# A change to a kernel

A Trainium2 kernel in raw Bass. Each change is traced through the code before it is run; then its result is given, and at the end why.

## The inputs

The reference program's inputs, by name, type and shape:

~~~text
x: float32 [64, 32, 512]
itok_B_8_3872: int32 [64]
L0_cond_log_dt: float32 [32]
L0_cond_C: float32 [32, 64, 2]
L0_cond_log_A_real: float32 [32, 64]
L0_cond_A_imag: float32 [32, 64]
L0_cond_D: float32 [32]
L0_ffn_w_gate: float32 [1376, 512]
L0_ffn_w_up: float32 [1376, 512]
L0_ffn_w_down: float32 [512, 1376]
L0_ffn_s_gate: float32 [1]
L0_ffn_s_up: float32 [1]
L0_ffn_s_down: float32 [1]
~~~

## The kernel

This version passes the check below.

~~~python
from contextlib import ExitStack
import concourse.bass as bass
from concourse import mybir
P = 128
ALU = mybir.AluOpType
ACT = mybir.ActivationFunctionType
AX = mybir.AxisListType
BF16 = mybir.dt.bfloat16
F32 = mybir.dt.float32
I32 = mybir.dt.int32
ROUND = 1.5 * 2.0 ** 23
EPS = 1e-5
SQRT7 = 7.0 ** 0.5
LOG2E = 1.4426950408889634
LN2_HI, LN2_LO = 0.693145751953125, 1.42860677e-06
TWO_PI = (6.28125, 0.0019352436065673828, 6.3618434e-08)
HALF_PI = 1.5707963267948966
def adaln_ffn(nc, x, length, log_dt, C, log_A_real, A_imag, Dskip,
              w_gate, w_up, w_down, s_gate, s_up, s_down, out):
    B, H, L = x.shape
    N = log_A_real.shape[1]
    I = w_gate.shape[0]
    assert B * 2 == P and L == 4 * P and N * 2 == P and w_gate.shape[1] == L
    T = B * H // P
    KB = L // P
    IB = -(-I // P)
    IR = I - (IB - 1) * P
    HG = H // 2
    JB = 32
    JA = L // JB
    CH = [(0, 416), (416, 512), (928, I - 928)]
    NC = len(CH)
    IG = -(-IB // 2)
    SPLIT = 6
    IT_SPLIT = 6
    k_back = nc.dram_tensor("k_back", [H, L + P], F32, kind="Internal")
    with ExitStack() as ctx:
        def sb(name, shape, dt=F32):
            return ctx.enter_context(nc.sbuf_tensor(name, shape, dt))
        def psum(name):
            return ctx.enter_context(nc.psum_tensor(name, [P, 512], F32))
        def sem(name):
            return ctx.enter_context(nc.semaphore(name))
        gate_ps = [psum("gate_ps0"), psum("gate_ps1")]
        up_ps = [psum("up_ps0"), psum("up_ps1")]
        tr_act_ps = psum("tr_act_ps")
        tr_dve_ps = psum("tr_dve_ps")
        conv_ps = psum("conv_ps")
        down_ps = psum("down_ps")
        wt_ps = [up_ps[0], up_ps[1], gate_ps[0], gate_ps[1]]
        DOWN_ACT, DOWN_DVE = (0, 2, 4, 5), (1, 3)
        def down_bank(g):
            return conv_ps if g in DOWN_DVE else down_ps
        ident = sb("ident", [P, P])
        ident_bf = sb("ident_bf", [P, P], BF16)
        averaging = sb("averaging", [P, P])
        zeros = sb("zeros", [HG, P])
        round_col = sb("round_col", [P, 1])
        unround_col = sb("unround_col", [P, 1])
        steps = sb("steps", [P, L])
        par_in = sb("par_in", [HG, 5, 2, N])
        c_in = sb("c_in", [HG, 2, N, 2])
        ldt_in = sb("ldt_in", [HG, 2])
        par = sb("par", [P, 5, HG])
        ex = sb("ex", [P, 2, HG])
        ek = sb("ek", [P, 2 * HG])
        er = sb("er", [P, 2 * HG])
        eq = sb("eq", [P, 2 * HG])
        ei = sb("ei", [P, 2 * HG], I32)
        es = sb("es", [P, 2 * HG], I32)
        em = sb("em", [P, 2 * HG])
        avec = sb("avec", [P, 2, HG])
        inv_a2 = sb("inv_a2", [P, 3, HG])
        dta = sb("dta", [P, 2, 2, HG])
        tk = sb("tk", [P, 2 * HG])
        tr = sb("tr", [P, 2 * HG])
        trig = sb("trig", [P, 2, 2 * HG])
        tz = sb("tz", [P, 2, 2 * HG])
        tq = sb("tq", [P, 2, 2 * HG])
        tw = sb("tw", [P, 2 * HG])
        cs = sb("cs", [P, 2, HG])
        c1 = sb("c1", [P, 2, HG])
        c2 = sb("c2", [P, 2, HG])
        f = sb("f", [P, 2, 2 * HG, JB + 1])
        ka = sb("ka", [P, 2, HG, JA])
        kb1 = sb("kb1", [P, HG, JB])
        d_sel = sb("d_sel", [P, JA])
        d_row = sb("d_row", [P, HG, JB])
        d_in = sb("d_in", [P, HG])
        k_sb = sb("k_sb", [3 * 32, HG, JB])
        raw = [sb("raw_gate", [P, IB, L]), sb("raw_up", [P, IB, L]), sb("raw_down", [P, KB, I])]
        tern = [sb("tern_gate", [P, IB, L], BF16), sb("tern_up", [P, IB, L], BF16),
                sb("tern_down", [P, KB, I], BF16)]
        gate_t = sb("gate_t", [P, KB, I], BF16)
        up_t = sb("up_t", [P, KB, I], BF16)
        down_t = sb("down_t", [P, IB, L], BF16)
        wsum = sb("wsum", [P, 3, 2])
        weps = sb("weps", [P, 3])
        winv = sb("winv", [P, 3])
        scl = sb("scl", [P, 3])
        wscale = sb("wscale", [P, 3])
        wscale_dn = sb("wscale_dn", [P, 1])
        len_i = sb("len_i", [P, 1], I32)
        lens = sb("lens", [P, 1])
        x_in = [sb(f"x_in{p}", [P, L]) for p in range(2)]
        x_res = [sb(f"x_res{p}", [P, L]) for p in range(2)]
        toep = [sb(f"toep{p}", [P, 2, L]) for p in range(2)]
        x_t = sb("x_t", [P, KB, P])
        y = sb("y", [P, L])
        y_r = sb("y_r", [P, L])
        y_q = sb("y_q", [P, L], BF16)
        ysum = [sb(f"ysum{p}", [P, 1]) for p in range(2)]
        ybe = sb("ybe", [P, 1])
        yinv = sb("yinv", [P, 1])
        yscale = sb("yscale", [P, 1])
        beta = [sb(f"beta{p}", [P, 1]) for p in range(2)]
        gu_scale = [sb(f"gu_scale{p}", [P, 2]) for p in range(2)]
        q_t = [sb(f"q_t{p}", [P, KB, P], BF16) for p in range(2)]
        g2 = [sb(f"g2_{p}", [P, 512]) for p in range(2)]
        inter = sb("inter", [P, I])
        imax = sb("imax", [P, NC])
        gamma = sb("gamma", [P, 1])
        gam127 = sb("gam127", [P, 1])
        iscale = sb("iscale", [P, 1])
        oscale = [sb(f"oscale{p}", [P, 1]) for p in range(2)]
        inter_q = sb("inter_q", [P, I], BF16)
        i_t = sb("i_t", [P, IB, P], BF16)
        o_sb = [sb(f"o_sb{p}", [P, L]) for p in range(2)]
        pt = [inter[:, i * HG * JB // 2:(i + 1) * HG * JB // 2] for i in range(4)]
        steps_i = o_sb[0][:].bitcast(I32)
        par_loaded = sem("par_loaded")
        d_loaded = sem("d_loaded")
        rest_loaded = sem("rest_loaded")
        w_loaded = [[sem(f"w_loaded{m}{i}") for i in range(2)] for m in range(3)]
        x_loaded = [sem(f"x_loaded{p}") for p in range(2)]
        res_loaded = [sem(f"res_loaded{p}") for p in range(2)]
        toep_loaded = [sem(f"toep_loaded{p}") for p in range(2)]
        stored = [sem(f"stored{p}") for p in range(2)]
        k_zeroed = sem("k_zeroed")
        k_stored = [sem(f"k_stored{i}") for i in range(3)]
        pool_step = sem("pool_step")
        cs_inputs = sem("cs_inputs")
        cs_ready = sem("cs_ready")
        pool_consts = sem("pool_consts")
        dve_consts = sem("dve_consts")
        dve_step = sem("dve_step")
        zeros_ready = sem("zeros_ready")
        par_packed = sem("par_packed")
        ident_ready = sem("ident_ready")
        par_turned = sem("par_turned")
        par_copied = sem("par_copied")
        tables_ready = sem("tables_ready")
        k_summed = sem("k_summed")
        k_ready = sem("k_ready")
        w_summed = sem("w_summed")
        w_mean_ps = sem("w_mean_ps")
        winv_ready = sem("winv_ready")
        w_rounded = sem("w_rounded")
        w_tern = [[sem(f"w_tern{m}{i}") for i in range(2)] for m in range(3)]
        w_turned = sem("w_turned")
        w_copied = sem("w_copied")
        down_turned = sem("down_turned")
        down_act_copied = sem("down_act_copied")
        down_dve_copied = sem("down_dve_copied")
        xt_turned = sem("xt_turned")
        xt_copied = sem("xt_copied")
        conv_done = sem("conv_done")
        y_masked = sem("y_masked")
        y_summed = sem("y_summed")
        yscale_ready = sem("yscale_ready")
        y_rounded = sem("y_rounded")
        y_quant = sem("y_quant")
        q_turned = sem("q_turned")
        q_copied = sem("q_copied")
        gu_done = sem("gu_done")
        relu_done = sem("relu_done")
        g2_ready = sem("g2_ready")
        inter_ready = sem("inter_ready")
        inter_quant = sem("inter_quant")
        last_quant = sem("last_quant")
        it_turned = sem("it_turned")
        it_act_copied = sem("it_act_copied")
        it_dve_copied = sem("it_dve_copied")
        down_done = sem("down_done")
        out_ready = sem("out_ready")
        def wait(eng, s, v):
            if not isinstance(v, int) or v > 0:
                eng.wait_ge(s, v)
        def weight_part(m, i):
            first, n = (SPLIT * P, I) if m == 2 else (SPLIT, IB)
            cut = slice(0, first) if i == 0 else slice(first, n)
            return (slice(None), slice(None), cut) if m == 2 else (slice(None), cut, slice(None))
        def in_dram(t, tile, half):
            return t[:, bass.ds(2 * tile + half, 1), :].rearrange("b h s -> b (h s)")
        def half_rows(half):
            return slice(half * B, (half + 1) * B)
        LOOP0, LOOP1 = 2, T - 2
        def iterations(eng, body, last=T):
            for m in range(LOOP0):
                body(m, m // 2, m % 2, m)
            with eng.Fori(LOOP0 // 2, LOOP1 // 2) as i:
                for p in range(2):
                    body(2 * i + p, i, p, None)
            for m in range(LOOP1, last + 1):
                body(m, m // 2, m % 2, m)
        def down_blocks(g):
            c, bank = 2 * g, down_bank(g)[:].bitcast(BF16)
            if c < IB - 1:
                return down_t[:, c:c + 2, :], bank.rearrange("p (c o) -> p c o", c=2)
            return down_t[0:IR, c, :], bank[0:IR, 0:L]
        PAR_LOADS, REST_LOADS = 5, 5
        K_EARLY = 4
        K_PARTS = [(0, 0, K_EARLY), (0, K_EARLY, HG), (1, 0, HG)]
        block = ctx.enter_context(nc.Block())
        @block.sync
        def _(sp):
            for dst, src in (
                (par_in[:, 0], log_A_real.rearrange("(g h) n -> h g n", g=2)),
                (par_in[:, 1], A_imag.rearrange("(g h) n -> h g n", g=2)),
                (c_in[:].rearrange("h g n c -> h g (n c)"), C.rearrange("(g h) n c -> h g (n c)", g=2)),
            ):
                sp.dma_start(dst, src).then_inc(par_loaded, 16)
            def load_x(tile, p):
                for half in range(2):
                    sp.dma_start(x_in[p][half_rows(half), :], in_dram(x, tile, half)).then_inc(x_loaded[p], 16)
            def load_inner(m, w):
                full = w[0:(IB - 1) * P, :].rearrange("(c p) k -> p c k", p=P)
                sp.dma_start(raw[m][:, 0:SPLIT, :], full[:, 0:SPLIT, :]).then_inc(w_loaded[m][0], 16)
                sp.dma_start(raw[m][:, SPLIT:IB - 1, :], full[:, SPLIT:, :]).then_inc(w_loaded[m][1], 16)
                sp.dma_start(raw[m][0:IR, IB - 1, :], w[(IB - 1) * P:I, :]).then_inc(w_loaded[m][1], 16)
            load_inner(0, w_gate)
            load_inner(1, w_up)
            load_x(0, 0)
            load_x(1, 1)
            down_rows = w_down.rearrange("(c p) i -> p c i", p=P)
            for i in range(2):
                s = weight_part(2, i)
                sp.dma_start(raw[2][s], down_rows[s]).then_inc(w_loaded[2][i], 16)
            sp.wait_ge(zeros_ready, 1)
            for g in range(2):
                heads = k_back.ap()[g * HG:(g + 1) * HG]
                sp.dma_start(heads[:, L:L + P], zeros[:]).then_inc(k_zeroed, 16)
            def load_toep(tile, p):
                src = bass.AP(k_back, (2 * tile) * (L + P), [[1, P], [L + P, 2], [1, L]])
                sp.dma_start(toep[p][:], src).then_inc(toep_loaded[p], 16)
            def store_k(i):
                g, h0, h1 = K_PARTS[i]
                sp.wait_ge(k_ready, i + 1)
                dst = k_back.ap()[g * HG + h0:g * HG + h1, 0:L].rearrange("h (a b) -> a h b", b=JB)
                sp.dma_start(dst, k_sb[32 * i:32 * i + JA, h0:h1, :]).then_inc(k_stored[i], 16)
            store_k(0)
            sp.wait_ge(k_zeroed, 32)
            sp.wait_ge(k_stored[0], 16)
            load_toep(0, 0)
            load_toep(1, 1)
            store_k(1)
            store_k(2)
            sp.wait_ge(k_stored[1], 16)
            sp.wait_ge(k_stored[2], 16)
            def body(m, j, p, k):
                n = m + 2
                if k is None or k < T - 2:
                    sp.wait_ge(xt_turned, n - 1)
                    load_x(n, p)
                    sp.wait_ge(conv_done, n - 1)
                    load_toep(n, p)
                if k is None or k >= 2:
                    sp.wait_ge(out_ready, m - 1)
                    for half in range(2):
                        sp.dma_start(in_dram(out, m - 2, half), o_sb[p][half_rows(half), :]).then_inc(stored[p], 16)
                if k is None or k < T:
                    for half in range(2):
                        sp.dma_start(x_res[p][half_rows(half), :], in_dram(x, m, half)).then_inc(res_loaded[p], 16)
            iterations(sp, body, T + 1)
            for p in range(2):
                sp.wait_ge(stored[p], 32 * (T // 2))
        @block.gpsimd
        def _(pool):
            nc.gpsimd.memset(ident[:], 0.0).then_inc(pool_consts, 1)
            nc.gpsimd.iota(steps_i, pattern=[[1, L]], base=0, channel_multiplier=0).then_inc(pool_consts, 1)
            pool.wait_ge(pool_consts, 1)
            nc.gpsimd.affine_select(out=ident[:], in_=ident[:], compare_op=ALU.not_equal, fill=1.0, base=0,
                                    pattern=[[-1, P]], channel_multiplier=1).then_inc(pool_consts, 1)
            for dst, src in (
                (len_i[0:B], length.rearrange("(b a) -> b a", a=1)),
                (len_i[B:P], length.rearrange("(b a) -> b a", a=1)),
                (scl[:, 0:1], bass.AP(s_gate.tensor, 0, [[0, P], [1, 1]])),
                (scl[:, 1:2], bass.AP(s_up.tensor, 0, [[0, P], [1, 1]])),
                (scl[:, 2:3], bass.AP(s_down.tensor, 0, [[0, P], [1, 1]])),
            ):
                pool.dma_start(dst, src).then_inc(rest_loaded, 16)
            def weight_round(m, i):
                pool.wait_ge(winv_ready, m + 1)
                s = weight_part(m, i)
                nc.gpsimd.tensor_scalar(raw[m][s], raw[m][s], winv[:, m:m + 1], ROUND,
                                        ALU.mult, ALU.add).then_inc(w_rounded, 1)
            steps_done = [0]
            def step(ins):
                ins.then_inc(pool_step, 1)
                steps_done[0] += 1
                pool.wait_ge(pool_step, steps_done[0])
            def both(a):
                return a.broadcast_to([P, 2, HG])
            tt = nc.gpsimd.tensor_tensor
            pool.wait_ge(cs_inputs, 1)
            w = f[:, :, 0:HG, 1]
            tt(c1[:], w, both(par[:, 2:3]), ALU.mult)
            step(tt(c2[:], w, both(par[:, 3:4]), ALU.mult))
            tt(cs[:, 0], c1[:, 0], c2[:, 1], ALU.subtract)
            step(tt(cs[:, 1], c1[:, 1], c2[:, 0], ALU.add))
            tt(c1[:], cs[:], both(avec[:, 0:1]), ALU.mult)
            step(tt(c2[:], cs[:], both(avec[:, 1:2]), ALU.mult))
            tt(cs[:, 0], c1[:, 0], c2[:, 1], ALU.add)
            step(tt(cs[:, 1], c1[:, 1], c2[:, 0], ALU.subtract))
            tt(cs[:], cs[:], both(inv_a2[:, 2:3]), ALU.mult).then_inc(cs_ready, 1)
            for m in range(2):
                for i in range(2):
                    weight_round(m, i)
            weight_round(2, 0)
            pool.wait_ge(w_rounded, 5)
            s = weight_part(2, 0)
            nc.gpsimd.tensor_scalar(tern[2][s], raw[2][s], 1.0, -ROUND, ALU.mult, ALU.add).then_inc(w_tern[2][0], 1)
        @block.tensor
        def _(pe):
            pe.wait_ge(pool_consts, 3)
            pe.wait_ge(par_packed, 1)
            for i in range(5):
                mm = pe.transpose(tr_act_ps[:, i * HG:(i + 1) * HG],
                                  par_in[:, i].rearrange("h g n -> h (g n)"), ident[0:HG, 0:HG])
            mm.then_inc(par_turned, 1)
            def mean(m):
                pe.wait_ge(w_summed, 2 * (m + 1))
                wait(pe, winv_ready, m)
                for i in range(2):
                    mm = pe.matmul(down_ps[:, m:m + 1], averaging[:], wsum[:, m, i:i + 1],
                                   start=(i == 0), stop=(i == 1))
                mm.then_inc(w_mean_ps, 1)
            def xt(n, j, p):
                pe.wait_ge(x_loaded[p], 32 * (j + 1))
                wait(pe, xt_copied, n)
                wait(pe, it_act_copied, n - 2)
                for i in range(KB):
                    mm = pe.transpose(tr_act_ps[:, i * P:(i + 1) * P], x_in[p][:, i * P:(i + 1) * P], ident[:])
                mm.then_inc(xt_turned, 1)
            def conv(n, j, p):
                pe.wait_ge(xt_copied, n + 1)
                pe.wait_ge(toep_loaded[p], 16 * (j + 1))
                wait(pe, y_masked, n)
                for i in range(KB):
                    for half in range(2):
                        mm = pe.matmul(conv_ps[half * B:(half + 1) * B, 0:L - i * P],
                                       x_t[:, i, half * B:(half + 1) * B], toep[p][:, half, i * P:L],
                                       start=(i == 0), stop=(i == KB - 1))
                mm.then_inc(conv_done, 1)
            def qt(n):
                pe.wait_ge(y_quant, n + 1)
                wait(pe, q_copied, n)
                wait(pe, it_dve_copied, n - 1)
                for i in range(KB):
                    mm = pe.transpose(tr_dve_ps[:, i * P // 2:(i + 1) * P // 2].bitcast(BF16),
                                      y_q[:, i * P:(i + 1) * P], ident_bf[:])
                mm.then_inc(q_turned, 1)
            def turn_inner(m, g0, groups):
                for g in groups:
                    k = g0 + g
                    pe.wait_ge(w_tern[m][0 if 2 * g + 2 <= SPLIT else 1], 1)
                    wait(pe, w_copied, k - 3)
                    bank = wt_ps[k % 4][:].bitcast(BF16).rearrange("p (k c) -> p k c", k=KB)
                    for c in range(2 * g, min(2 * g + 2, IB)):
                        r = P if c < IB - 1 else IR
                        o = (c - 2 * g) * P
                        for i in range(KB):
                            mm = pe.transpose(bank[:, i, o:o + r], tern[m][0:r, c, i * P:(i + 1) * P],
                                              ident_bf[0:r, 0:r])
                    mm.then_inc(w_turned, 1)
            def turn_down(g):
                pe.wait_ge(w_tern[2][0 if 2 * g + 2 <= SPLIT else 1], 1)
                if g in DOWN_DVE:
                    pe.wait_ge(y_masked, 2)
                    wait(pe, down_dve_copied, DOWN_DVE.index(g))
                else:
                    wait(pe, down_act_copied, DOWN_ACT.index(g))
                bank = down_bank(g)[:].bitcast(BF16).rearrange("p (c o) -> p c o", c=2)
                for c in range(2 * g, min(2 * g + 2, IB)):
                    r = P if c < IB - 1 else IR
                    for i in range(KB):
                        mm = pe.transpose(bank[0:r, c - 2 * g, i * P:(i + 1) * P],
                                          tern[2][:, i, c * P:c * P + r], ident_bf[:])
                mm.then_inc(down_turned, 1)
            def keep_clock(n):
                for _ in range(n):
                    pe.matmul(conv_ps[:], ident_bf[:], steps[:, 0:L // 2].bitcast(BF16), start=True, stop=True)
            mean(0)
            pe.wait_ge(ident_ready, 1)
            pe.wait_ge(par_copied, 1)
            xt(0, 0, 0)
            mean(1)
            keep_clock(5)
            turn_inner(0, 0, range(3))
            pe.wait_ge(tables_ready, 1)
            def k_head(i, h):
                g = K_PARTS[i][0]
                one, rows_g = slice(g * N, g * N + 1), slice(g * N, (g + 1) * N)
                dst = tr_dve_ps[32 * i:32 * i + JA, h * JB:(h + 1) * JB]
                pe.matmul(dst, d_sel[one, :], d_row[one, h], start=True, stop=False)
                pe.matmul(dst, ka[rows_g, 0, h], kb1[rows_g, h], start=False, stop=False)
                return pe.matmul(dst, ka[rows_g, 1, h], f[rows_g, 1, h, 0:JB], start=False, stop=True)
            for h in range(K_EARLY):
                mm = k_head(0, h)
            mm.then_inc(k_summed, 1)
            for h in range(HG):
                k_head(2, h)
                if h >= K_EARLY:
                    mm = k_head(1, h)
            mm.then_inc(k_summed, 1)
            turn_inner(0, 0, range(3, IG))
            keep_clock(3)
            turn_inner(1, IG, range(0, 2))
            keep_clock(3)
            conv(0, 0, 0)
            mean(2)
            xt(1, 0, 1)
            turn_inner(1, IG, range(2, IG))
            conv(1, 0, 1)
            pe.wait_ge(k_ready, 3)
            qt(0)
            pe.wait_ge(w_copied, 2 * IG)
            def products(m, p, c):
                c0, cn = CH[c]
                bank = (NC * p + c) % 2
                pe.wait_ge(q_copied, m + 1)
                wait(pe, relu_done, NC * m + c - 1)
                wait(pe, inter_ready, NC * m + c - 1)
                for i in range(KB):
                    pe.matmul(gate_ps[bank][:, 0:cn], q_t[p][:, i, :], gate_t[:, i, c0:c0 + cn],
                              start=(i == 0), stop=(i == KB - 1))
                    mm = pe.matmul(up_ps[bank][:, 0:cn], q_t[p][:, i, :], up_t[:, i, c0:c0 + cn],
                                   start=(i == 0), stop=(i == KB - 1))
                mm.then_inc(gu_done, 1)
            def turn_inter(m, k):
                if k == T:
                    pe.wait_ge(y_masked, T)
                    keep_clock(8)
                    pe.wait_ge(last_quant, 1)
                else:
                    pe.wait_ge(inter_quant, m)
                pe.wait_ge(xt_copied, m + 2 if k is None else min(k + 2, T))
                for c in range(IT_SPLIT):
                    mm = pe.transpose(tr_act_ps[:, c * P // 2:(c + 1) * P // 2].bitcast(BF16),
                                      inter_q[:, c * P:(c + 1) * P], ident_bf[:])
                mm.then_inc(it_turned, 1)
                if k == T:
                    pe.wait_ge(inter_quant, m)
                pe.wait_ge(q_copied, m + 1 if k is None else min(k + 1, T))
                for c in range(IT_SPLIT, IB):
                    r = P if c < IB - 1 else IR
                    o = (c - IT_SPLIT) * P // 2
                    mm = pe.transpose(tr_dve_ps[0:r, o:o + P // 2].bitcast(BF16),
                                      inter_q[:, c * P:c * P + r], ident_bf[:])
                mm.then_inc(it_turned, 1)
            def down(m, k):
                pe.wait_ge(it_act_copied, m)
                if k == 1:
                    pe.wait_ge(down_act_copied, len(DOWN_ACT))
                    pe.wait_ge(down_dve_copied, len(DOWN_DVE))
                wait(pe, out_ready, m - 1)
                for c in range(IB):
                    if c == IT_SPLIT:
                        pe.wait_ge(it_dve_copied, m)
                    r = P if c < IB - 1 else IR
                    mm = pe.matmul(down_ps[:], i_t[0:r, c, :], down_t[0:r, c, :],
                                   start=(c == 0), stop=(c == IB - 1))
                mm.then_inc(down_done, 1)
            def body(m, j, p, k):
                if k is None or k < T:
                    products(m, p, 0)
                if k is None or k >= 1:
                    turn_inter(m, k)
                if k == 0:
                    turn_down(0)
                if k is None or k < T:
                    products(m, p, 1)
                    if k == 0:
                        turn_down(1)
                    products(m, p, 2)
                    if k == 0:
                        turn_down(2)
                if k is None or k < T - 2:
                    xt(m + 2, j + 1, p)
                if k == 0:
                    turn_down(3)
                if k is None or k >= 1:
                    down(m, k)
                if k is None or k < T - 1:
                    qt(m + 1)
                if k == 0:
                    turn_down(4)
                    pe.wait_ge(down_dve_copied, 2)
                if k is None or k < T - 2:
                    conv(m + 2, j + 1, p)
                if k == 0:
                    turn_down(5)
            iterations(pe, body)
        @block.scalar
        def _(act):
            def part(tensors, m, i):
                return tensors[m][weight_part(m, i)]
            def weight_sum(m, i):
                act.wait_ge(w_loaded[m][i], 16 if m == 2 or i == 0 else 32)
                nc.scalar.activation(part(tern, m, i), part(raw, m, i), ACT.Abs,
                                     accum_out=wsum[:, m, i:i + 1]).then_inc(w_summed, 1)
            def weight_tern(m, i):
                act.wait_ge(w_rounded, 2 * m + i + 1)
                nc.scalar.activation(part(tern, m, i), part(raw, m, i), ACT.Sign,
                                     bias=unround_col[:]).then_inc(w_tern[m][i], 1)
            def down_copy(g):
                act.wait_ge(down_turned, g + 1)
                dst, src = down_blocks(g)
                nc.scalar.activation(dst, src, ACT.Sign).then_inc(down_act_copied, 1)
            def xt_copy(n):
                act.wait_ge(xt_turned, n + 1)
                nc.scalar.copy(x_t[:].rearrange("p k t -> p (k t)"), tr_act_ps[:]).then_inc(xt_copied, 1)
            def y_sum(n, p):
                act.wait_ge(y_masked, n + 1)
                nc.scalar.activation(y_r[:], y[:], ACT.Abs, accum_out=ysum[p][:]).then_inc(y_summed, 1)
            def y_round(n):
                act.wait_ge(yscale_ready, n + 1)
                nc.scalar.activation(y_r[:], y[:], ACT.Identity, bias=round_col[:],
                                     scale=yscale[:]).then_inc(y_rounded, 1)
            for g in range(2):
                act.dma_start(ldt_in[:, g:g + 1],
                              log_dt[g * HG:(g + 1) * HG].rearrange("(h a) -> h a", a=1)).then_inc(par_loaded, 16)
            for g in range(2):
                act.dma_start(d_in[g * N:g * N + 1],
                              Dskip[g * HG:(g + 1) * HG].rearrange("(a h) -> a h", a=1)).then_inc(d_loaded, 16)
            act.wait_ge(dve_consts, 1)
            weight_sum(0, 0)
            weight_sum(0, 1)
            weight_sum(1, 0)
            weight_sum(1, 1)
            weight_tern(0, 0)
            weight_tern(0, 1)
            xt_copy(0)
            weight_tern(1, 0)
            weight_sum(2, 0)
            weight_sum(2, 1)
            xt_copy(1)
            y_sum(0, 0)
            y_round(0)
            def body(m, j, p, k):
                def relu_square(c):
                    cn = CH[c][1]
                    bank = (NC * p + c) % 2
                    act.wait_ge(gu_done, NC * m + c + 1)
                    wait(act, inter_ready, NC * m + c - 1)
                    nc.scalar.activation(g2[bank][:, 0:cn], gate_ps[bank][:, 0:cn], ACT.Relu,
                                         scale=gu_scale[p][:, 0:1]).then_inc(relu_done, 1)
                    act.wait_ge(relu_done, NC * m + c + 1)
                    nc.scalar.activation(g2[bank][:, 0:cn], g2[bank][:, 0:cn],
                                         ACT.Square).then_inc(g2_ready, 1)
                if k == 1:
                    down_copy(5)
                if k is None or k < T:
                    act.wait_ge(yscale_ready, m + 1)
                    relu_square(0)
                if k is None or k < T - 1:
                    y_sum(m + 1, 1 - p)
                if k == 0:
                    down_copy(0)
                if k is None or k >= 1:
                    act.wait_ge(it_turned, 2 * m - 1)
                    nc.scalar.copy(i_t[:, 0:IT_SPLIT, :].rearrange("p c t -> p (c t)"),
                                   tr_act_ps[:, 0:IT_SPLIT * P // 2].bitcast(BF16)).then_inc(it_act_copied, 1)
                if k is None or k < T:
                    relu_square(1)
                if k is None or k < T - 1:
                    y_round(m + 1)
                if k is None or k < T:
                    relu_square(2)
                if k == 0:
                    down_copy(2)
                if k is None or k < T - 2:
                    xt_copy(m + 2)
                if k == 0:
                    down_copy(4)
            iterations(act, body)
        @block.vector
        def _(dve):
            v = nc.vector
            count = [0]
            def mark(ins):
                ins.then_inc(dve_step, 1)
                count[0] += 1
                return count[0]
            def after(n):
                dve.wait_ge(dve_step, n)
            def step(ins):
                after(mark(ins))
            v.memset(f[:, :, :, 0], 0.0)
            v.memset(round_col[:], ROUND)
            v.memset(unround_col[:], -ROUND)
            for m in range(2):
                v.memset(raw[m][IR:P, IB - 1, :], 0.0)
            v.memset(averaging[:], 1.0 / (I * L)).then_inc(dve_consts, 1)
            v.memset(zeros[:], 0.0).then_inc(zeros_ready, 1)
            v.memset(d_sel[:, 0:JA - 1], 0.0)
            v.memset(d_sel[:, JA - 1:JA], 1.0)
            v.memset(d_row[:], 0.0)
            dve.wait_ge(pool_consts, 3)
            v.tensor_copy(steps[:], steps_i)
            v.tensor_copy(ident_bf[:], ident[:]).then_inc(ident_ready, 1)
            dve.wait_ge(par_loaded, 16 * PAR_LOADS)
            v.tensor_copy(par_in[:, 2], c_in[:, :, :, 0])
            v.tensor_copy(par_in[:, 3], c_in[:, :, :, 1])
            v.tensor_copy(par_in[:, 4], ldt_in[:].rearrange("h (g a) -> h g a", a=1).broadcast_to([HG, 2, N])
                          ).then_inc(par_packed, 1)
            dve.wait_ge(par_turned, 1)
            v.tensor_copy(par[:].rearrange("p i h -> p (i h)"), tr_act_ps[:, 0:5 * HG]).then_inc(par_copied, 1)
            dve.wait_ge(par_copied, 1)
            FACT = [1.0]
            for d in range(1, 8):
                FACT.append(FACT[-1] * d)
            arg = par[:, 0:5:4]
            two = [t[:].rearrange("p (i h) -> p i h", i=2) for t in (ek, er, eq, ei, es)]
            k, r, q, i, s = two
            step(v.tensor_scalar(k, arg, LOG2E, ROUND, ALU.mult, ALU.add))
            step(v.tensor_scalar(k, k, ROUND, -127.0, ALU.subtract, ALU.max))
            step(v.scalar_tensor_tensor(out=r, in0=k, scalar=-LN2_HI, in1=arg, op0=ALU.mult, op1=ALU.add))
            n = mark(v.scalar_tensor_tensor(out=r, in0=k, scalar=-LN2_LO, in1=r, op0=ALU.mult, op1=ALU.add))
            ni = mark(v.tensor_scalar(i, k, 128.0, 127.0, ALU.min, ALU.add))
            after(n)
            n = mark(v.tensor_scalar(q, r, 1.0 / FACT[7], None, ALU.mult))
            after(ni)
            v.tensor_scalar(s, i, 23, None, ALU.logical_shift_left)
            for d in range(6, 0, -1):
                after(n)
                n = mark(v.scalar_tensor_tensor(out=q, in0=q, scalar=1.0 / FACT[d], in1=r,
                                                op0=ALU.add, op1=ALU.mult))
            after(n)
            step(v.scalar_tensor_tensor(out=ex[:], in0=q, scalar=1.0, in1=s.bitcast(F32),
                                        op0=ALU.add, op1=ALU.mult))
            v.tensor_scalar(avec[:, 0], ex[:, 0], -1.0, None, ALU.mult)
            v.tensor_copy(avec[:, 1], par[:, 1])
            v.scalar_tensor_tensor(out=dta[:, 0, 0], in0=ex[:, 0], scalar=-1.0, in1=ex[:, 1],
                                   op0=ALU.mult, op1=ALU.mult)
            v.tensor_tensor(dta[:, 1, 0], par[:, 1], ex[:, 1], ALU.mult)
            v.scalar_tensor_tensor(out=dta[:, 0, 1], in0=ex[:, 0], scalar=-float(JB), in1=ex[:, 1],
                                   op0=ALU.mult, op1=ALU.mult)
            step(v.scalar_tensor_tensor(out=dta[:, 1, 1], in0=par[:, 1], scalar=float(JB), in1=ex[:, 1],
                                        op0=ALU.mult, op1=ALU.mult))
            re, im = (dta[:, i].rearrange("p t h -> p (t h)") for i in range(2))
            half, rest = trig[:, 0], trig[:, 1]
            e = mark(v.tensor_scalar(ek[:], re, LOG2E, ROUND, ALU.mult, ALU.add))
            t = mark(v.tensor_scalar(tk[:], im, 0.15915494309189535, ROUND, ALU.mult, ALU.add))
            after(e)
            e = mark(v.tensor_scalar(ek[:], ek[:], ROUND, -127.0, ALU.subtract, ALU.max))
            after(t)
            t = mark(v.tensor_scalar(tk[:], tk[:], ROUND, None, ALU.subtract))
            after(e)
            e = mark(v.scalar_tensor_tensor(out=er[:], in0=ek[:], scalar=-LN2_HI, in1=re, op0=ALU.mult, op1=ALU.add))
            after(t)
            t = mark(v.scalar_tensor_tensor(out=tr[:], in0=tk[:], scalar=-TWO_PI[0], in1=im,
                                            op0=ALU.mult, op1=ALU.add))
            after(e)
            e = mark(v.scalar_tensor_tensor(out=er[:], in0=ek[:], scalar=-LN2_LO, in1=er[:],
                                            op0=ALU.mult, op1=ALU.add))
            after(t)
            t = mark(v.scalar_tensor_tensor(out=tr[:], in0=tk[:], scalar=-TWO_PI[1], in1=tr[:],
                                            op0=ALU.mult, op1=ALU.add))
            ni = mark(v.tensor_scalar(ei[:], ek[:], 128.0, 127.0, ALU.min, ALU.add))
            after(t)
            t = mark(v.scalar_tensor_tensor(out=tr[:], in0=tk[:], scalar=-TWO_PI[2], in1=tr[:],
                                            op0=ALU.mult, op1=ALU.add))
            e = mark(v.tensor_scalar(eq[:], er[:], 1.0 / FACT[7], None, ALU.mult))
            after(t)
            t = mark(v.tensor_scalar(half, tr[:], 0.5, None, ALU.mult))
            v.tensor_scalar(es[:], ei[:], 23, None, ALU.logical_shift_left)
            after(t)
            t = mark(v.scalar_tensor_tensor(out=rest, in0=half, scalar=-1.0, in1=half, op0=ALU.mult, op1=ALU.min))
            e = mark(v.scalar_tensor_tensor(out=eq[:], in0=eq[:], scalar=1.0 / FACT[6], in1=er[:],
                                            op0=ALU.add, op1=ALU.mult))
            after(t)
            t = mark(v.tensor_scalar(rest, rest, HALF_PI, None, ALU.add))
            after(e)
            e = mark(v.scalar_tensor_tensor(out=eq[:], in0=eq[:], scalar=1.0 / FACT[5], in1=er[:],
                                            op0=ALU.add, op1=ALU.mult))
            after(t)
            t = mark(v.tensor_tensor(tz[:], trig[:], trig[:], ALU.mult))
            coef = [1.0]
            for d in range(1, 8):
                coef.append(-coef[-1] / ((2 * d) * (2 * d + 1)))
            after(e)
            e = mark(v.scalar_tensor_tensor(out=eq[:], in0=eq[:], scalar=1.0 / FACT[4], in1=er[:],
                                            op0=ALU.add, op1=ALU.mult))
            after(t)
            t = mark(v.tensor_scalar(tq[:], tz[:], coef[7], None, ALU.mult))
            for d in range(6, 0, -1):
                if d > 3:
                    after(e)
                    e = mark(v.scalar_tensor_tensor(out=eq[:], in0=eq[:], scalar=1.0 / FACT[d - 3], in1=er[:],
                                                    op0=ALU.add, op1=ALU.mult))
                elif d == 3:
                    after(e)
                    e = mark(v.tensor_scalar(em[:], es[:].bitcast(F32), -1.0, None, ALU.add))
                    mark(v.tensor_tensor(eq[:], eq[:], es[:].bitcast(F32), ALU.mult))
                    e = mark(v.tensor_tensor(inv_a2[:, 0:2], avec[:], avec[:], ALU.mult))
                elif d == 2:
                    after(e)
                    v.tensor_tensor(em[:], em[:], eq[:], ALU.add)
                    e = mark(v.tensor_tensor(inv_a2[:, 2], inv_a2[:, 0], inv_a2[:, 1], ALU.add))
                else:
                    after(e)
                    e = mark(v.tensor_scalar(inv_a2[:, 2], inv_a2[:, 2], 0.5, None, ALU.mult))
                after(t)
                t = mark(v.scalar_tensor_tensor(out=tq[:], in0=tq[:], scalar=coef[d], in1=tz[:],
                                                op0=ALU.add, op1=ALU.mult))
            after(e)
            v.reciprocal(inv_a2[:, 2], inv_a2[:, 2])
            after(t)
            step(v.scalar_tensor_tensor(out=trig[:], in0=tq[:], scalar=1.0, in1=trig[:], op0=ALU.add, op1=ALU.mult))
            v.scalar_tensor_tensor(out=tz[:, 0], in0=trig[:, 0], scalar=-2.0, in1=trig[:, 0],
                                   op0=ALU.mult, op1=ALU.mult)
            step(v.scalar_tensor_tensor(out=tz[:, 1], in0=trig[:, 0], scalar=2.0, in1=trig[:, 1],
                                        op0=ALU.mult, op1=ALU.mult))
            step(v.scalar_tensor_tensor(out=tw[:], in0=tz[:, 0], scalar=1.0, in1=em[:], op0=ALU.add, op1=ALU.mult))
            v.tensor_tensor(f[:, 0, :, 1], tw[:], tz[:, 0], ALU.add)
            v.scalar_tensor_tensor(out=f[:, 1, :, 1], in0=em[:], scalar=1.0, in1=tz[:, 1],
                                   op0=ALU.add, op1=ALU.mult).then_inc(cs_inputs, 1)
            dve.wait_ge(cs_inputs, 1)
            def double(k, n, heads):
                fr, fi = f[:, 0, 0:heads, 1:n + 1], f[:, 1, 0:heads, 1:n + 1]
                gr, gi = (f[:, c, 0:heads, k:k + 1].broadcast_to([P, heads, n]) for c in range(2))
                ts = [t[:, 0:heads * n].rearrange("p (h j) -> p h j", h=heads) for t in pt]
                v.scalar_tensor_tensor(out=ts[0], in0=fr, scalar=1.0, in1=gr, op0=ALU.add, op1=ALU.mult)
                v.tensor_tensor(ts[1], fi, gi, ALU.mult)
                v.scalar_tensor_tensor(out=ts[2], in0=fr, scalar=1.0, in1=gi, op0=ALU.add, op1=ALU.mult)
                n1 = mark(v.scalar_tensor_tensor(out=ts[3], in0=gr, scalar=1.0, in1=fi, op0=ALU.add, op1=ALU.mult))
                after(n1)
                n2 = mark(v.tensor_tensor(ts[0], ts[0], ts[1], ALU.subtract))
                v.tensor_tensor(f[:, 1, 0:heads, k + 1:k + n + 1], ts[2], ts[3], ALU.add)
                after(n2)
                step(v.tensor_tensor(f[:, 0, 0:heads, k + 1:k + n + 1], ts[0], fr, ALU.add))
            def weight_mean(m):
                dve.wait_ge(w_mean_ps, m + 1)
                v.tensor_copy(wscale[:, m:m + 1], down_ps[:, m:m + 1])
                step(v.tensor_scalar(weps[:, m:m + 1], down_ps[:, m:m + 1], EPS, None, ALU.add))
                v.reciprocal(winv[:, m:m + 1], weps[:, m:m + 1]).then_inc(winv_ready, 1)
            k = 1
            while k < JB:
                double(k, k, 2 * HG if k < JA else HG)
                k *= 2
                if k == 8:
                    weight_mean(0)
                if k == JB:
                    weight_mean(1)
            dve.wait_ge(cs_ready, 1)
            csr, csi = (cs[:, c].rearrange("p (h a) -> p h a", a=1).broadcast_to([P, HG, JA]) for c in range(2))
            ar, ai = f[:, 0, HG:2 * HG, 0:JA], f[:, 1, HG:2 * HG, 0:JA]
            ts = [t.rearrange("p (h a) -> p h a", h=HG) for t in pt]
            v.scalar_tensor_tensor(out=ts[0], in0=ar, scalar=1.0, in1=csr, op0=ALU.add, op1=ALU.mult)
            v.tensor_tensor(ts[1], ai, csi, ALU.mult)
            v.scalar_tensor_tensor(out=ts[2], in0=ar, scalar=1.0, in1=csi, op0=ALU.add, op1=ALU.mult)
            v.tensor_tensor(ts[3], ai, csr, ALU.mult)
            dve.wait_ge(d_loaded, 32)
            for g in range(2):
                v.tensor_copy(d_row[g * N:g * N + 1, :, 0], d_in[g * N:g * N + 1, :])
            step(v.tensor_scalar(kb1[:], f[:, 0, 0:HG, 0:JB], 1.0, None, ALU.add))
            v.tensor_tensor(ka[:, 0, :, ::-1], ts[0], ts[1], ALU.subtract)
            v.scalar_tensor_tensor(out=ka[:, 1, :, ::-1], in0=ts[2], scalar=-1.0, in1=ts[3],
                                   op0=ALU.mult, op1=ALU.subtract).then_inc(tables_ready, 1)
            def weight_copy(m, g):
                k = m * IG + g
                dve.wait_ge(w_turned, k + 1)
                c0, c1 = 2 * g * P, min((2 * g + 2) * P, I)
                bank = wt_ps[k % 4][:].bitcast(BF16).rearrange("p (k c) -> p k c", k=KB)
                v.tensor_scalar((gate_t, up_t)[m][:, :, c0:c1], bank[:, :, 0:c1 - c0], 1.0, None,
                                ALU.min).then_inc(w_copied, 1)
            def down_copy(g):
                dve.wait_ge(down_turned, g + 1)
                dst, src = down_blocks(g)
                v.tensor_scalar(dst, src, -1.0, 1.0, ALU.max, ALU.min).then_inc(down_dve_copied, 1)
            def y_mask(n):
                dve.wait_ge(conv_done, n + 1)
                v.scalar_tensor_tensor(out=y[:], in0=steps[:], scalar=lens[:], in1=conv_ps[:, ::-1],
                                       op0=ALU.is_lt, op1=ALU.mult).then_inc(y_masked, 1)
            def y_scale(n, p, step):
                dve.wait_ge(y_summed, n + 1)
                v.tensor_scalar(beta[p][:], ysum[p][:], 1.0 / L, None, ALU.mult)
                step(v.tensor_scalar(ybe[:], ysum[p][:], 1.0 / L, EPS, ALU.mult, ALU.add))
                step(v.reciprocal(yinv[:], ybe[:]))
                v.tensor_scalar(gu_scale[p][:], wscale[:, 0:2], beta[p][:], None, ALU.mult)
                v.tensor_scalar(yscale[:], yinv[:], SQRT7, None, ALU.mult).then_inc(yscale_ready, 1)
            def y_quantise(n):
                dve.wait_ge(y_rounded, n + 1)
                v.tensor_scalar(y_q[:], y_r[:], ROUND, -8.0, ALU.subtract, ALU.max).then_inc(y_quant, 1)
            def q_copy(n, p):
                dve.wait_ge(q_turned, n + 1)
                v.tensor_scalar(q_t[p][:].rearrange("p k t -> p (k t)"), tr_dve_ps[:, 0:L // 2].bitcast(BF16),
                                7.0, None, ALU.min).then_inc(q_copied, 1)
            def k_copy(i):
                g, h0, h1 = K_PARTS[i]
                dve.wait_ge(k_summed, min(i, 1) + 1)
                rows_i = slice(32 * i, 32 * i + JA)
                bank = tr_dve_ps[rows_i, :].rearrange("a (h b) -> a h b", b=JB)
                v.tensor_copy(k_sb[rows_i, h0:h1, :], bank[:, h0:h1, ::-1]).then_inc(k_ready, 1)
            weight_copy(0, 0)
            weight_copy(0, 1)
            k_copy(0)
            weight_copy(0, 2)
            dve.wait_ge(rest_loaded, 16 * REST_LOADS)
            v.tensor_copy(lens[:], len_i[:])
            step(v.tensor_tensor(wscale[:, 0:2], wscale[:, 0:2], scl[:, 0:2], ALU.mult))
            k_copy(1)
            k_copy(2)
            dve.wait_ge(w_rounded, 4)
            s = weight_part(1, 1)
            v.tensor_scalar(tern[1][s], raw[1][s], ROUND, -1.0, ALU.subtract, ALU.max).then_inc(w_tern[1][1], 1)
            for g in range(3, IG):
                weight_copy(0, g)
            for g in range(2):
                weight_copy(1, g)
            y_mask(0)
            weight_mean(2)
            dve.wait_ge(winv_ready, 3)
            v.scalar_tensor_tensor(out=wscale_dn[:], in0=wscale[:, 2:3], scalar=1.0 / 127.0,
                                   in1=scl[:, 2:3], op0=ALU.mult, op1=ALU.mult)
            weight_copy(1, 2)
            y_scale(0, 0, step)
            weight_copy(1, 3)
            weight_copy(1, 4)
            y_quantise(0)
            weight_copy(1, 5)
            q_copy(0, 0)
            y_mask(1)
            s = weight_part(2, 1)
            step(v.tensor_scalar(raw[2][s], raw[2][s], winv[:, 2:3], ROUND, ALU.mult, ALU.add))
            v.tensor_scalar(tern[2][s], raw[2][s], ROUND, None, ALU.subtract).then_inc(w_tern[2][1], 1)
            STEPS = 7
            BEFORE = [count[0]]
            def body(m, j, p, k):
                done = [0]
                def step(ins):
                    ins.then_inc(dve_step, 1)
                    done[0] += 1
                    dve.wait_ge(dve_step, BEFORE[0] + done[0] if k is not None
                                else BEFORE[0] + STEPS * (m - LOOP0) + done[0])
                def gated(c):
                    c0, cn = CH[c]
                    bank = (NC * p + c) % 2
                    dve.wait_ge(g2_ready, NC * m + c + 1)
                    v.scalar_tensor_tensor(out=inter[:, c0:c0 + cn], in0=up_ps[bank][:, 0:cn],
                                           scalar=gu_scale[p][:, 1:2], in1=g2[bank][:, 0:cn],
                                           op0=ALU.mult, op1=ALU.mult).then_inc(inter_ready, 1)
                    dve.wait_ge(inter_ready, NC * m + c + 1)
                    return v.tensor_reduce(imax[:, c:c + 1], inter[:, c0:c0 + cn], AX.X, ALU.max,
                                           apply_absolute_value=True)
                if k is None or 1 <= k < T:
                    dve.wait_ge(inter_quant, m)
                if k is None or k < T:
                    gated(0)
                if k is None or k < T - 1:
                    y_scale(m + 1, 1 - p, step)
                if k is None or k >= 1:
                    dve.wait_ge(it_turned, 2 * m)
                    nb = IB - 1 - IT_SPLIT
                    v.tensor_copy(i_t[:, IT_SPLIT:IB - 1, :].rearrange("p c t -> p (c t)"),
                                  tr_dve_ps[:, 0:nb * P // 2].bitcast(BF16))
                    v.tensor_copy(i_t[0:IR, IB - 1, :], tr_dve_ps[0:IR, nb * P // 2:(nb + 1) * P // 2].bitcast(BF16)
                                  ).then_inc(it_dve_copied, 1)
                if k is None or k < T:
                    gated(1)
                if k == 0:
                    down_copy(1)
                if k is None or k < T - 1:
                    y_quantise(m + 1)
                if k == 0:
                    down_copy(3)
                if k is None or k < T:
                    step(gated(2))
                if k is None or k < T - 1:
                    q_copy(m + 1, 1 - p)
                if k is None or k < T:
                    step(v.tensor_reduce(gamma[:], imax[:], AX.X, ALU.max))
                    v.tensor_scalar(oscale[p][:], gamma[:], wscale_dn[:], None, ALU.mult)
                    step(v.tensor_scalar(gam127[:], gamma[:], EPS, 1.0 / 127.0, ALU.add, ALU.mult))
                    step(v.reciprocal(iscale[:], gam127[:]))
                    if k != T - 1:
                        step(v.tensor_scalar(inter[:], inter[:], iscale[:], ROUND, ALU.mult, ALU.add))
                        v.tensor_scalar(inter_q[:], inter[:], ROUND, None, ALU.subtract).then_inc(inter_quant, 1)
                    else:
                        for cut, ready in ((slice(0, IT_SPLIT * P), last_quant), (slice(IT_SPLIT * P, I), inter_quant)):
                            step(v.tensor_scalar(inter[:, cut], inter[:, cut], iscale[:], ROUND, ALU.mult, ALU.add))
                            v.tensor_scalar(inter_q[:, cut], inter[:, cut], ROUND, None,
                                            ALU.subtract).then_inc(ready, 1)
                if k is None or k >= 1:
                    dve.wait_ge(down_done, m)
                    before = (m - 1) // 2 if k is not None else (j - 1 + p)
                    dve.wait_ge(res_loaded[1 - p], 32 * (before + 1))
                    if k is None or before > 0:
                        dve.wait_ge(stored[1 - p], 32 * before)
                    v.scalar_tensor_tensor(out=o_sb[1 - p][:], in0=down_ps[:], scalar=oscale[1 - p][:],
                                           in1=x_res[1 - p][:], op0=ALU.mult, op1=ALU.add).then_inc(out_ready, 1)
                if k is None or k < T - 2:
                    y_mask(m + 2)
                if k is not None:
                    BEFORE[0] += done[0]
                else:
                    assert done[0] == STEPS, done
                    if p == 1:
                        BEFORE[0] += STEPS * (LOOP1 - LOOP0)
            iterations(dve, body)
_INS = ['x', 'itok_B_8_3872', 'L0_cond_log_dt', 'L0_cond_C', 'L0_cond_log_A_real', 'L0_cond_A_imag', 'L0_cond_D',
        'L0_ffn_w_gate', 'L0_ffn_w_up', 'L0_ffn_w_down', 'L0_ffn_s_gate', 'L0_ffn_s_up', 'L0_ffn_s_down']
_OUTS = [((64, 32, 512), 'float32')]
def kernel(**inputs):
    import numpy as _np
    import concourse.bacc as _bacc
    from concourse import mybir as _mybir
    from concourse.bass_utils import run_bass_kernel_spmd as _run
    nc = _bacc.Bacc("TRN2", target_bir_lowering=False, num_devices=1)
    arrays, args = {}, []
    for name in _INS:
        a = _np.ascontiguousarray(inputs[name])
        arrays[f"in_{name}_dram"] = a
        args.append(nc.dram_tensor(f"in_{name}_dram", a.shape, _mybir.dt.from_np(a.dtype), kind="ExternalInput").ap())
    for i, (shape, dtype) in enumerate(_OUTS):
        dt = _mybir.dt.from_np(_np.dtype(dtype))
        args.append(nc.dram_tensor(f"out_{i}_dram", shape, dt, kind="ExternalOutput").ap())
    adaln_ffn(nc, *args)
    r = _run(nc, [arrays], core_ids=[0])
    return r.results[0]["out_0_dram"]
~~~

## The check

Each version is built for the chip and then run in the instruction-level simulator with its race detector on. The run must end, and the outputs must be finite and agree with the reference within bounds. A version can fail by a data race, a semaphore race, a deadlock, NaN or inf, wrong values, a read of memory that it has not written, or a refusal by the build. The simulator fills memory that was never written with NaN and refuses most reads of bytes that still belong to an earlier tile.

## Change 1, to the kernel above

~~~diff
--- before.py
+++ after.py
@@ -264,16 +264,12 @@
                     load_x(n, p)
                     sp.wait_ge(conv_done, n - 1)
                     load_toep(n, p)
-                if k is None or k >= 2:
+                if k is None or 2 <= k < T:
                     sp.wait_ge(out_ready, m - 1)
-                    for half in range(2):
-                        sp.dma_start(in_dram(out, m - 2, half), o_sb[p][half_rows(half), :]).then_inc(stored[p], 16)
                 if k is None or k < T:
                     for half in range(2):
                         sp.dma_start(x_res[p][half_rows(half), :], in_dram(x, m, half)).then_inc(res_loaded[p], 16)
-            iterations(sp, body, T + 1)
-            for p in range(2):
-                sp.wait_ge(stored[p], 32 * (T // 2))
+            iterations(sp, body, T - 1)
         @block.gpsimd
         def _(pool):
             nc.gpsimd.memset(ident[:], 0.0).then_inc(pool_consts, 1)
@@ -320,6 +316,14 @@
             pool.wait_ge(w_rounded, 5)
             s = weight_part(2, 0)
             nc.gpsimd.tensor_scalar(tern[2][s], raw[2][s], 1.0, -ROUND, ALU.mult, ALU.add).then_inc(w_tern[2][0], 1)
+            def body(m, j, p, k):
+                if k is None or k >= 2:
+                    pool.wait_ge(out_ready, m - 1)
+                    for half in range(2):
+                        pool.dma_start(in_dram(out, m - 2, half), o_sb[p][half_rows(half), :]).then_inc(stored[p], 16)
+            iterations(pool, body, T + 1)
+            for p in range(2):
+                pool.wait_ge(stored[p], 32 * (T // 2))
         @block.tensor
         def _(pe):
             pe.wait_ge(pool_consts, 3)
~~~

### Trace

1. Hunks. (a) `sync` body: the guard becomes `2 <= k < T`, the `out_ready` wait stays, and the two output stores from `o_sb[p]` with their `stored[p]` increments go. `iterations(sp, body, T + 1)` becomes `T - 1`, and the final waits on `stored` go. (b) `gpsimd`: after the last `tensor_scalar`, a new body waits on `out_ready`, stores `o_sb[p]` and increments `stored[p]`; it runs to T + 1 and ends with the `stored` waits. No buffer or shape changes.

2. Trip counts. B = 64, H = 32, so T = 16, LOOP0 = 2 and LOOP1 = 14. `iterations` runs m = 0, 1 unrolled, then `Fori(1, 7)` with p = 0, 1 for m = 2..13, then `range(14, last + 1)`. For `sync`, last = 15 gives m = 14, 15. For `gpsimd`, last = 17 gives m = 14..17.

3. Are all tiles stored once? Pool does nothing at m = 0, 1. At m = 2 it waits `out_ready` >= 1 and stores tile 0 from `o_sb[0]`. At m = 9, p = 1, it waits 8 and stores tile 7 from `o_sb[1]`. At m = 17, p = 1, it waits 16 and stores tile 15. That is sixteen tiles, eight per slot.

4. Does the store read the finished slot? At DVE trip m the output goes to `o_sb[1 - p]` for tile m - 1 and increments `out_ready` to m. Tile 0 is written at m = 1, p = 1, slot 0, count 1. Tile 15 is written at m = 16, p = 0, slot 1, count 16. Both match step 3.

5. Can DVE overwrite a slot while Pool's DMA reads it? For tile 2 (m = 3, p = 1), `before` = j - 1 + p = 1, so DVE waits `stored[0]` >= 32. Tile 0's two DMAs bring exactly 2 * 16. For tile 15 (m = 16), `before` = 7, so it waits `stored[1]` >= 224, the sum for tiles 1, 3, ..., 13. The full count means landed data, and the DMA skill page says only the full increment does.

6. Could a later store's increments fill an earlier wait on `stored`? Tile 2's store needs `out_ready` >= 3, and DVE posts that only after its wait on `stored[0]` >= 32. So two tiles of one slot are never in flight together, and the 32 comes only from tile 0. Changing the issuing queue leaves this chain intact; `stored` has a single issuing engine again.

7. Does the `x_res` load on `sync` keep its guard? Loading tile m overwrites tile m - 2 in slot p. The wait `sp.wait_ge(out_ready, m - 1)` remains for m = 2..15, and count m - 1 means DVE has read tile m - 2's residual. At m = 15 it waits for 14, so tile 13 is consumed. Trips 16 and 17 issued only stores before, as loads were under `k < T`, so cutting them loses nothing. The waits for x and `toep` loads, `xt_turned` and `conv_done`, are untouched.

8. Does `sync` end with transfers unobserved? Its last DMAs are `x_res` for tiles 14 and 15; DVE waits `res_loaded` at 32 * 8 for each slot before the last outputs. Pool waits `stored[p]` at 32 * 8 = 256 for each slot, so every output has landed before Pool leaves the block.

9. Could Pool arrive too late and lock the ring? Before its new body it waits for `cs_inputs`, `winv_ready` 1 to 3 and `w_rounded` 5. Pool's own five `weight_round` calls give that 5, and `winv_ready` 3 comes from `weight_mean(2)` before DVE's main loop. None needs a store. DVE needs `stored` first at m = 3, for tile 0; Pool needs only `out_ready` 1, posted at m = 1. There is no cycle, and `sync` no longer stalls behind anything new.

10. Is a Pool DMA legal here? Float32 to float32, SBUF to DRAM, 64 partitions by 2 KiB, no transpose or cast: the DMA page allows plain copies from GpSimd through software descriptors. The dynamic DRAM offset `2 * tile + half` is the expression used on SP; `Fori` and waits on expressions appear on other engines. Rows are contiguous, so descriptors are few.

11. Does `o_sb[0]` still collide with `steps_i`? Pool's `iota` writes it; DVE copies it to `steps` after `pool_consts` 3, and DVE writes `o_sb[0]` only later with stores behind `out_ready`. Shared port blocking between DVE and GpSimd costs time, as the SBUF page describes a lock that is released after each instruction.

12. Weighing. No fault is met. The riskiest new access is Pool's read of `o_sb[p]` in the loop, closed by `pool.wait_ge(out_ready, m - 1)` before and by `dve.wait_ge(stored[1 - p], 32 * before)` after. What remains uncertain is how the builder treats register offsets on the Pool queue. The forecast is a pass.

Verdict before the run: it passes the check (chance of passing: 90 in 100).

### Result

The version passed the check. It also gave the right result on a Trainium2 chip.

## Why change 1 passed

A near version failed with a data race:

~~~text
RaceCondition: Single-core race (core 0)
WRITE(x_res0) without proper synchronization with prior op WRITE(x_res0) that updates res_loaded0 to 16, but this WRITE only waited on res_loaded0 >= 0. Both are SDMA packets (numbered per (queue, engine) ring, over the whole run, in the order their producers registered them): prior is packets on HWDGE queue of SP (qSPDynamicHW) engines 0,1,2,3,4,5,6,7,8,9,10,11,12,13,14,15 (#25 on engine 0); current is packets on HWDGE queue of SP (qSPDynamicHW) engines 0,1,2,3,4,5,6,7,8,9,10,11,12,13,14,15 (#35 on engine 0): same ring (engine 0), but no packet from #25 up to (not including) #35 carries DMB o [cut]
[cut]
~~~

From that version to this one:

~~~diff
--- before.py
+++ after.py
@@ -265,4 +265,6 @@
                     sp.wait_ge(conv_done, n - 1)
                     load_toep(n, p)
+                if k is None or 2 <= k < T:
+                    sp.wait_ge(out_ready, m - 1)
                 if k is None or k < T:
                     for half in range(2):
~~~

Moving the stores to Pool most easily breaks the `x_res[p]` loads left on `sync`. Slot p holds tile m - 2 until DVE's final `scalar_tensor_tensor` reads `x_res[1 - p]` and raises `out_ready` to m - 1. The kept `sp.wait_ge(out_ready, m - 1)` under `2 <= k < T` orders both that read and, through DVE's `res_loaded` wait, the earlier load before the reload. In the kernel before the change, the same wait stood ahead of the stores and covered the loads after them.

The near version lacks those two lines. The message shows a write of `x_res0` that had only waited on `res_loaded0 >= 0`, while the prior write takes it to 16. The pair is likely the first half-load of tile 0 against a load of tile 2. The remaining waits on `xt_turned` and `conv_done` say nothing about `x_res`. Sharing an SP ring did not help, and the DMA skill page says that two DMAs through the same engine are not ordered; the completion semaphore is the ordering.

The moved store stays closed: Pool waits for `out_ready` before reading `o_sb[p]`, and DVE waits for `stored[1 - p]` at `32 * before` before overwriting it. The near version was not run on a chip as far as the result shows.

The trace in hindsight. The forecast was right. Step 7 decided it: it noted that the kept wait guards the reload of `x_res` and that count m - 1 means tile m - 2's residual is consumed. It named DVE's read, while the near message reports the load against load; the same `out_ready` chain orders both. Recounted: T is 16, `sync` ends at m = 15, Pool at m = 17, each slot's `stored` ends at 256, and DVE's last wait is 224. Step 12 ranked the `o_sb[p]` read as riskiest, although the near failure fell on `x_res`. Its doubt about register offsets on the Pool queue is settled by the pass and the chip run.

To carry over. When stores move to another engine's queue, check whether the wait in front of them also protected later loads on the old queue; here the `x_res[p]` reload still needs `out_ready`, since a shared DMA ring does not order two writes.
